# A change to a kernel

A Trainium2 kernel in Tile for eight cores. Each change is traced through the code before it is run; then its result is given, and at the end why.

## The inputs

From the reference program:

~~~python
kernel_name = 'mk_adaln_d1_jaxref_r8_c6b569'
~~~

The reference program's inputs, by name, type and shape, before any split over the cores:

~~~text
L0_attn_x: bfloat16 [16, 256, 256]
L0_attn_Wq: bfloat16 [256, 256]
L0_attn_bq: bfloat16 [256]
L0_attn_Wk: bfloat16 [256, 256]
L0_attn_bk: bfloat16 [256]
L0_attn_Wv: bfloat16 [256, 256]
L0_attn_bv: bfloat16 [256]
L0_attn_Wo: bfloat16 [256, 256]
L0_attn_bo: bfloat16 [256]
L0_attn_spiral_weight: bfloat16 [16]
L0_attn_helix_rotation: bfloat16 [256]
L0_ffn_gate_w: bfloat16 [256, 32]
L0_ffn_wg: bfloat16 [32, 256, 96]
L0_ffn_wu: bfloat16 [32, 256, 96]
L0_ffn_wd: bfloat16 [32, 96, 256]
L0_ffn_sg: bfloat16 [256, 192]
L0_ffn_su: bfloat16 [256, 192]
L0_ffn_sd: bfloat16 [192, 256]
L0_c: bfloat16 [16, 256]
L0_wmod: bfloat16 [256, 1536]
~~~

## The kernel

This version passes the check below.

~~~python
import numpy as np
import concourse.bass as bass
import concourse.tile as tile
from concourse import mybir
from concourse.kernels.custom_comms.mesh import tile_mesh_allgather_device
F32 = mybir.dt.float32
F16 = mybir.dt.float16
BF = mybir.dt.bfloat16
AF = mybir.ActivationFunctionType
ALU = mybir.AluOpType
AX = mybir.AxisListType
ET = mybir.EngineType
NB = 24
def input_shard_spec():
    return {
        "L0_attn_x": (("core_a", "core_b", "hbm"), None, None),
        "L0_c": (("core_a", "core_b", "hbm"), None),
    }
def _const16():
    ident = np.eye(128, dtype=np.float16)
    sel = np.zeros((128, 2, 128), np.float16)
    for e in range(2):
        for i in range(4):
            sel[32 * i + e, e, :] = 1
    ones = np.ones((128, 128), np.float16)
    mask = np.zeros((128, 2), np.float16)
    for e in range(2):
        mask[:, e] = (np.arange(128) // 16) % 2 == e
    return np.concatenate([ident, sel.reshape(128, 256), ones, mask], axis=1)
def kernel(tc, ins, outs):
    nc = tc.nc
    out = outs[0]
    g = {k.replace("L0_attn_", "").replace("L0_ffn_", "").replace("L0_", ""): v for k, v in ins.items()}
    c16_d = nc.inline_tensor(_const16(), name="c16")
    with (
        tc.sbuf_pool(name="sb", bufs=1) as P,
        tc.sbuf_pool(name="wk", bufs=2) as W,
        tc.psum_pool(name="ps", bufs=1) as PS,
        tc.manual_schedule(engines={ET.PE, ET.Activation, ET.DVE, ET.Pool, ET.SP}),
    ):
        xs = P.tile([128, 4, 256], BF, name="xs")
        cT = P.tile([128, 2, 2], BF, name="cT")
        wmod = P.tile([128, 2, 1536], BF, name="wmod")
        c16 = P.tile([128, 514], F16, name="c16")
        vec = P.tile([128, 6, 2], BF, name="vec")
        wnat = P.tile([128, 4, 2, 256], BF, name="wnat")
        wg = P.tile([128, 2, 32, 96], BF, name="wg")
        wu = P.tile([128, 2, 32, 96], BF, name="wu")
        wd = P.tile([128, 24, 256], BF, name="wd")
        gw = P.tile([128, 2, 32], BF, name="gw")
        sg = P.tile([128, 2, 192], BF, name="sg")
        su = P.tile([128, 2, 192], BF, name="su")
        sd = P.tile([96, 2, 256], BF, name="sd")
        x2d = g["x"].rearrange("b s d -> (b s) d").rearrange("(k p) d -> p k d", p=128)
        wm = g["wmod"].rearrange("(p j) n -> p j n", j=2)
        def wload(n, k):
            nc.sync.dma_start(out=wnat[:, n], in_=g[k].rearrange("(j p) d -> p j d", p=128))
        def vload(eng, n, k):
            eng.dma_start(out=vec[:, n], in_=g[k].rearrange("(j p) -> p j", p=128))
        nc.sync.dma_start(out=xs[:, 0:2], in_=x2d[:, 0:2])
        nc.scalar.dma_start(out=cT[:], in_=g["c"].rearrange("b (p j) -> p b j", j=2))
        nc.gpsimd.dma_start(out=c16[:], in_=c16_d[:])
        nc.scalar.dma_start(out=wmod[:, :, 0:512], in_=wm[:, :, 0:512])
        vload(nc.sync, 0, "helix_rotation")
        wload(0, "Wq")
        sp = g["spiral_weight"]
        for j in range(2):
            nc.gpsimd.dma_start(
                out=vec[:, 5, j:j + 1],
                in_=sp[8 * j:8 * j + 8].unsqueeze(1).to_broadcast([8, 16]),
            )
        wload(1, "Wk")
        vload(nc.sync, 1, "bq")
        vload(nc.sync, 2, "bk")
        wload(2, "Wv")
        nc.sync.dma_start(out=xs[:, 2:4], in_=x2d[:, 2:4])
        vload(nc.sync, 3, "bv")
        vload(nc.sync, 4, "bo")
        nc.sync.dma_start(out=wmod[:, :, 512:1536], in_=wm[:, :, 512:1536])
        wload(3, "Wo")
        for j in range(2):
            nc.sync.dma_start(out=wg[:, j], in_=g["wg"][:, 128 * j:128 * j + 128].rearrange("e p f -> p e f"))
            nc.sync.dma_start(out=wu[:, j], in_=g["wu"][:, 128 * j:128 * j + 128].rearrange("e p f -> p e f"))
        nc.sync.dma_start(out=gw[:], in_=g["gate_w"].rearrange("(j p) n -> p j n", p=128))
        nc.sync.dma_start(out=sg[:], in_=g["sg"].rearrange("(j p) n -> p j n", p=128))
        nc.sync.dma_start(out=su[:], in_=g["su"].rearrange("(j p) n -> p j n", p=128))
        nc.sync.dma_start(out=sd[:], in_=g["sd"].rearrange("(p j) n -> p j n", j=2))
        nc.sync.dma_start(out=wd[:], in_=g["wd"].rearrange("e f d -> (e f) d").rearrange("(p c) d -> p c d", c=24))
        ident = c16[:, 0:128]
        sel = c16[:, 128:384].rearrange("p (e k) -> p e k", e=2)
        ones = c16[:, 384:512]
        mask = c16[:, 512:514]
        nhalf = P.tile([128, 2], F32, name="nhalf")
        warm = P.tile([128, 2], F32, name="warm")
        csF = P.tile([128, 2, 2], F32, name="csF")
        csT = P.tile([128, 2, 2, 2], F16, name="csT")
        y = P.tile([128, 2], F32, name="y")
        yr = P.tile([128, 2], F32, name="yr")
        f = P.tile([128, 2], F32, name="f")
        fE = P.tile([128, 2, 2], F32, name="fE")
        fb = P.tile([128, 2, 2], F32, name="fb")
        b32 = P.tile([128, 4, 2], F32, name="b32")
        mod = P.tile([128, 6, 2, 2], F32, name="mod")
        mlo = P.tile([128, 6, 2, 2], F32, name="mlo")
        WT = P.tile([128, 3, 2, 256], BF, name="WT")
        gaWo = P.tile([128, 2, 2, 256], F16, name="gaWo")
        dgb = P.tile([128, 2, 3, 2, 128], F16, name="dgb")
        gbb = P.tile([128, 2, 256], F32, name="gbb")
        gabo = P.tile([128, 2, 2], F32, name="gabo")
        hT = P.tile([128, 2, 512], F16, name="hT")
        qT = P.tile([128, 2, 2, 2, 256], F16, name="qT")
        kT = P.tile([128, 2, 2, 256], F16, name="kT")
        Va = P.tile([128, 4, 16, 17], F16, name="Va")
        mn = P.tile([128, 2, 2, 2, 128], BF, name="mn")
        aT = P.tile([128, 2, 2, 256], F16, name="aT")
        x2 = P.tile([128, 4, 256], F32, name="x2")
        h2T = P.tile([128, 2, 512], F16, name="h2T")
        C = P.tile([128, 512], BF, name="C")
        ao = P.tile([128, 2, 2, 2, 8, 16], F16, name="ao")
        acB = P.tile([128, 13, 2, 256], BF, name="acB")
        yb = P.tile([128, 4, 256], BF, name="yb")
        allb = P.tile([128, 2, 8, 512], BF, name="allb")
        def pair(nm, *shape, dt=F32):
            t = PS.tile([128, 2048 // mybir.dt.size(dt)], dt, name=nm, tag="p", bufs=8)
            n = int(np.prod(shape))
            names = "abcd"[:len(shape)]
            return t[:, 0:n].rearrange("p (%s) -> p %s" % (" ".join(names), " ".join(names)), **dict(zip(names, shape)))
        nc.vector.memset(warm[:], 0.0)
        nc.gpsimd.memset(nhalf[:], -0.5)
        nc.vector.memset(mn[:], 0.0)
        nc.vector.memset(Va[:, :, :, 16:17], 1.0)
        nc.scalar.activation(warm[:], warm[:], AF.Silu)
        def ln1_stats(b):
            mv = W.tile([128, 2, 2], F32, name="mv1")
            for q in range(2):
                st = W.tile([128, 6], F32, name="st1")
                nc.vector.bn_stats(st[:], xs[:, 2 * b + q])
                nc.vector.bn_aggr(mv[:, q], st[:])
            ve = W.tile([128, 2], F32, name="ve1")
            rs = W.tile([128, 2], F32, name="rs1")
            nc.vector.tensor_scalar(ve[:], mv[:, :, 1], 1e-5, None, ALU.add)
            nc.gpsimd.tensor_tensor(rs[:], ve[:], nhalf[:], ALU.pow)
            return mv, rs
        def ln1_norm(b, mv, rs, eng):
            xh = W.tile([128, 2, 256], F16, name="xh")
            for q in range(2):
                eng.tensor_scalar(xh[:, q], xs[:, 2 * b + q], mv[:, q, 0:1], rs[:, q:q + 1], ALU.subtract, ALU.mult)
            return xh
        def ln1_T(b, xh, dve=False):
            hp = pair("hp", 2, 256, dt=F16)
            for j in range(2):
                for q in range(2):
                    nc.tensor.transpose(hp[:, j, 128 * q:128 * q + 128], xh[:, q, 128 * j:128 * j + 128], ident)
            for j in range(2):
                hb = hT[:, j, 256 * b:256 * b + 256]
                if dve and j == 1:
                    nc.vector.tensor_scalar(hb, hp[:, j], mod[:, 1, j, b:b + 1], mod[:, 0, j, b:b + 1], ALU.mult, ALU.add)
                else:
                    nc.scalar.activation(hb, hp[:, j], AF.Identity, bias=mod[:, 0, j, b:b + 1], scale=mod[:, 1, j, b:b + 1])
        def wT(n, copy):
            wp = pair("wp", 2, 256)
            for jd in range(2):
                for jo in range(2):
                    nc.tensor.matmul(wp[:, jd, 128 * jo:128 * jo + 128], lhsT=wnat[:, n, jo, 128 * jd:128 * jd + 128], rhs=ident, start=True, stop=True)
            copy(WT[:, n], wp)
        def proj(b, T, dve=False):
            hb = hT[:, :, 256 * b:256 * b + 256]
            qk = [pair("qk", 256) for n in range(2)]
            for n in range(2):
                for j in range(2):
                    nc.tensor.matmul(qk[n], lhsT=WT[:, n, j, 128 * T:128 * T + 128], rhs=hb[:, j], start=(j == 0), stop=(j == 1))
            nc.scalar.activation(qT[:, b, T, 0], qk[0], AF.Identity, bias=fb[:, 0, T:T + 1], scale=fE[:, 0, T:T + 1])
            if dve:
                nc.vector.tensor_scalar(qT[:, b, T, 1], qk[0], fE[:, 1, T:T + 1], fb[:, 1, T:T + 1], ALU.mult, ALU.add)
                nc.vector.tensor_scalar(kT[:, b, T], qk[1], b32[:, 1, T:T + 1], None, ALU.add)
            else:
                nc.scalar.activation(qT[:, b, T, 1], qk[0], AF.Identity, bias=fb[:, 1, T:T + 1], scale=fE[:, 1, T:T + 1])
                nc.scalar.activation(kT[:, b, T], qk[1], AF.Identity, bias=b32[:, 1, T:T + 1])
        def proj_v(b):
            vp = pair("vp", 2, 256)
            for k in range(2):
                for j in range(2):
                    nc.tensor.matmul(vp[:, k], lhsT=hT[:, j, 256 * b + 128 * k:256 * b + 128 * k + 128], rhs=WT[:, 2, j], start=(j == 0), stop=(j == 1))
            nc.scalar.copy(Va[:, 2 * b:2 * b + 2, :, 0:16], vp.rearrange("p k (h d) -> p k h d", h=16))
        def S(u, q):
            b, T = u // 2, u % 2
            s = [pair("s", 2, 256) for _ in range(4)]
            for e in range(2):
                for i in range(4):
                    nc.tensor.matmul(s[i][:, e], lhsT=qT[32 * i:32 * i + 32, b, T, e, 128 * q:128 * q + 128], rhs=kT[32 * i:32 * i + 32, b, T], start=True, stop=True)
            mq = mn[:, b, T, q].rearrange("p (i r) -> p i r", r=32)
            for h in range(4):
                nc.vector.tensor_reduce(mq[:, h, 0:2], s[h], axis=AX.X, op=ALU.max, negate=True)
        def M(u):
            b, T = u // 2, u % 2
            mtp = pair("mtp", 256)
            for q in range(2):
                nc.tensor.matmul(mtp[:, 128 * q:128 * q + 128], lhsT=mn[:, b, T, q], rhs=ident, start=True, stop=True)
            mT = W.tile([128, 256], BF, name="mT")
            nc.scalar.copy(mT[:], mtp)
            pT = W.tile([128, 2, 4, 2, 256], F16, name="pT")
            mps[u] = mT, pT
        mps = {}
        def St(u, kb):
            b, T = u // 2, u % 2
            mT, pT = mps[u]
            t = [pair("t", 2, 256) for _ in range(4)]
            for e in range(2):
                for i in range(4):
                    nc.tensor.matmul(t[i][:, e], lhsT=kT[32 * i:32 * i + 32, b, T, 128 * kb:128 * kb + 128], rhs=qT[32 * i:32 * i + 32, b, T, e], start=True, stop=False)
                for i in range(4):
                    nc.tensor.matmul(t[i][:, e], lhsT=sel[32 * i:32 * i + 32, e], rhs=mT[32 * i:32 * i + 32], start=False, stop=True)
            for h in range(4):
                nc.scalar.activation(pT[:, kb, h], t[h], AF.Exp)
        def AV(u):
            b, T = u // 2, u % 2
            pT = mps[u][1]
            av = pair("av", 2, 8, 17)
            for q in range(2):
                for i in range(4):
                    for e in range(2):
                        n = 2 * i + e
                        for kb in range(2):
                            nc.tensor.matmul(av[:, q, n], lhsT=pT[:, kb, i, e, 128 * q:128 * q + 128], rhs=Va[:, 2 * b + kb, 8 * T + n], start=(kb == 0), stop=(kb == 1))
            return av
        def norm(u, av):
            b, T = u // 2, u % 2
            rec = W.tile([128, 2, 8], F32, name="rec")
            nc.vector.reciprocal(rec[:], av[:, :, :, 16])
            nc.vector.tensor_tensor(ao[:, b, T], av[:, :, :, 0:16], rec[:].unsqueeze(3).to_broadcast([128, 2, 8, 16]), ALU.mult)
        def aoT(u):
            b, T = u // 2, u % 2
            ap = pair("ap", 256, dt=F16)
            for q in range(2):
                nc.tensor.transpose(ap[:, 128 * q:128 * q + 128], ao[:, b, T, q].rearrange("p h d -> p (h d)"), ident)
            nc.scalar.activation(aT[:, b, T], ap, AF.Identity, bias=b32[:, 2, T:T + 1])
        def outproj(b):
            xp = pair("xp", 2, 256)
            for q in range(2):
                nc.tensor.matmul(xp[:, q], lhsT=ident, rhs=xs[:, 2 * b + q], start=True, stop=False, skip_group_check=True)
                for jb in range(2):
                    nc.tensor.matmul(xp[:, q, 128 * jb:128 * jb + 128], lhsT=ones, rhs=dgb[:, b, 1, jb], start=False, stop=False, skip_group_check=True)
                for j in range(2):
                    nc.tensor.matmul(xp[:, q], lhsT=aT[:, b, j, 128 * q:128 * q + 128], rhs=gaWo[:, b, j], start=False, stop=(j == 1), skip_group_check=True)
            nc.scalar.copy(x2[:, 2 * b:2 * b + 2], xp)
        def ln2(b):
            mv = W.tile([128, 2, 2], F32, name="mv2")
            for q in range(2):
                st = W.tile([128, 6], F32, name="st2")
                nc.vector.bn_stats(st[:], x2[:, 2 * b + q])
                nc.vector.bn_aggr(mv[:, q], st[:])
            ve = W.tile([128, 2], F32, name="ve2")
            rs = W.tile([128, 2], F32, name="rs2")
            nc.vector.tensor_scalar(ve[:], mv[:, :, 1], 1e-5, None, ALU.add)
            nc.gpsimd.tensor_tensor(rs[:], ve[:], nhalf[:], ALU.pow)
            return mv, rs
        def ln2_norm(b, mv, rs):
            xh = W.tile([128, 2, 256], F16, name="xh2")
            for q in range(2):
                nc.vector.tensor_scalar(xh[:, q], x2[:, 2 * b + q], mv[:, q, 0:1], rs[:, q:q + 1], ALU.subtract, ALU.mult)
            return xh
        def h2(b, xh):
            hp = pair("hp2", 2, 256, dt=F16)
            for j in range(2):
                for q in range(2):
                    nc.tensor.transpose(hp[:, j, 128 * q:128 * q + 128], xh[:, q, 128 * j:128 * j + 128], ident)
            for j in range(2):
                nc.scalar.activation(h2T[:, j, 256 * b:256 * b + 256], hp[:, j], AF.Identity, bias=mod[:, 3, j, b:b + 1], scale=mod[:, 4, j, b:b + 1])
        def logits(b):
            lp = pair("lp", 64)
            for q in range(2):
                for j in range(2):
                    nc.tensor.matmul(lp[:, 32 * q:32 * q + 32], lhsT=h2T[:, j, 256 * b + 128 * q:256 * b + 128 * q + 128], rhs=gw[:, j], start=(j == 0), stop=(j == 1))
            sc = W.tile([128, 2, 32], F32, name="sc")
            nc.scalar.activation(sc[:].rearrange("p q e -> p (q e)"), lp, AF.Exp, scale=-1.0)
            return sc
        def route(b, sc):
            nc.vector.tensor_scalar(sc[:], sc[:], 1.0, None, ALU.add)
            nc.vector.reciprocal(sc[:], sc[:])
            top = W.tile([128, 2, 8], F32, name="top")
            wt = W.tile([128, 2, 32], F32, name="wt")
            den = W.tile([128, 2], F32, name="den")
            wx = W.tile([128, 2, 32, 4], F16, name="wx")
            for q in range(2):
                nc.vector.max(top[:, q], sc[:, q])
            for q in range(2):
                nc.vector.scalar_tensor_tensor(wt[:, q], sc[:, q], top[:, q, 5:6], sc[:, q], ALU.is_ge, ALU.mult, accum_out=den[:, q:q + 1])
            nc.vector.tensor_scalar(den[:], den[:], 1e-20, None, ALU.add)
            nc.vector.reciprocal(den[:], den[:])
            for q in range(2):
                nc.vector.tensor_scalar(wx[:, q], wt[:, q].unsqueeze(2).to_broadcast([128, 32, 4]), den[:, q:q + 1], None, ALU.mult)
            return wx
        def ctr(b, wx):
            cp = pair("cp", 256, dt=F16)
            for q in range(2):
                nc.tensor.transpose(cp[:, 128 * q:128 * q + 128], wx[:, q].rearrange("p e r -> p (e r)"), ident)
            nc.scalar.copy(C[:, 256 * b:256 * b + 256], cp)
        def gated(m):
            sgn = W.tile([128, 2, 2], F32, name="sgn")
            nc.vector.tensor_scalar(sgn[:], mod[:, m], 0.0, 2.0, ALU.is_ge, ALU.mult)
            nc.vector.scalar_tensor_tensor(mod[:, m], mod[:, m], -1.0, mod[:, m], ALU.mult, ALU.max)
            nc.vector.tensor_scalar(mod[:, m], mod[:, m], 0.25, None, ALU.max)
            nc.vector.scalar_tensor_tensor(mod[:, m], sgn[:], -1.0, mod[:, m], ALU.add, ALU.mult)
        def modcols(m0, m1):
            mp = pair("mp", 6, 2, 4)
            for m in range(m0, m1):
                for jb in range(2):
                    for j in range(2):
                        cols = wmod[:, j, 256 * m + 128 * jb:256 * m + 128 * jb + 128]
                        nc.tensor.matmul(mp[:, m, jb], lhsT=cols, rhs=csT[:, j].rearrange("p h b -> p (h b)"), start=(j == 0), stop=(j == 1))
            nc.vector.tensor_copy(mlo[:, m0:m1], mp[:, m0:m1, :, 2:4])
            nc.vector.tensor_tensor(mod[:, m0:m1], mp[:, m0:m1, :, 0:2], mlo[:, m0:m1], ALU.add)
        def diag(b, n, col):
            for jb in range(2):
                nc.gpsimd.tensor_scalar(dgb[:, b, n, jb], ident, col[:, jb, b:b + 1], None, ALU.mult)
        def gawo(b):
            wp = pair("wp", 2, 256)
            for jd in range(2):
                for jo in range(2):
                    nc.tensor.matmul(wp[:, jd, 128 * jo:128 * jo + 128], lhsT=wnat[:, 3, jo, 128 * jd:128 * jd + 128], rhs=dgb[:, b, 0, jo], start=True, stop=True)
            nc.scalar.copy(gaWo[:, b], wp)
        MAGIC = 1.5 * 2.0 ** 23
        mvA, rsA = ln1_stats(0)
        nc.scalar.activation(csF[:], cT[:].rearrange("p b j -> p j b"), AF.Silu)
        nc.vector.tensor_copy(csT[:, :, 0], csF[:])
        nc.vector.tensor_tensor(csT[:, :, 1], csF[:], csT[:, :, 0], ALU.subtract)
        nc.vector.tensor_scalar(y[:], vec[:, 0], 1.0 / np.pi, None, ALU.mult)
        nc.vector.tensor_scalar(yr[:], y[:], MAGIC, -MAGIC, ALU.add, ALU.add)
        nc.vector.tensor_tensor(y[:], y[:], yr[:], ALU.subtract)
        nc.vector.tensor_scalar(y[:], y[:], 0.4999999, -0.4999999, ALU.min, ALU.max)
        nc.scalar.activation(f[:], y[:], AF.Sin, scale=float(2 * np.pi))
        nc.scalar.activation(warm[:], f[:], AF.Exp)
        xhA = ln1_norm(0, mvA, rsA, nc.vector)
        wT(0, nc.vector.tensor_copy)
        modcols(0, 2)
        nc.vector.tensor_scalar(mod[:, 1], mod[:, 1], 1.0, None, ALU.add)
        ln1_T(0, xhA, True)
        wT(1, nc.scalar.copy)
        nc.vector.scalar_tensor_tensor(f[:], f[:], 0.125, vec[:, 5], ALU.mult, ALU.mult)
        nc.vector.tensor_copy(b32[:, 0:2], vec[:, 1:3])
        nc.vector.tensor_tensor(fE[:], f[:].unsqueeze(1).to_broadcast([128, 2, 2]), mask.unsqueeze(2).to_broadcast([128, 2, 2]), ALU.mult)
        nc.vector.tensor_tensor(fb[:], fE[:], b32[:, 0].unsqueeze(1).to_broadcast([128, 2, 2]), ALU.mult)
        proj(0, 0, True)
        proj(0, 1)
        S(0, 0)
        mvB, rsB = ln1_stats(1)
        xhB = ln1_norm(1, mvB, rsB, nc.vector)
        S(0, 1)
        ln1_T(1, xhB)
        wT(2, nc.scalar.copy)
        proj(1, 0)
        S(1, 0)
        proj(1, 1)
        proj_v(0)
        proj_v(1)
        modcols(2, 6)
        M(0)
        gated(2)
        nc.vector.tensor_copy(b32[:, 2:4], vec[:, 3:5])
        for b in range(2):
            nc.vector.tensor_tensor(gabo[:, :, b], mod[:, 2, :, b], b32[:, 3], ALU.mult)
        for b in range(2):
            diag(b, 0, mod[:, 2])
            diag(b, 1, gabo[:])
        gated(5)
        nc.vector.tensor_scalar(mod[:, 4], mod[:, 4], 1.0, None, ALU.add)
        diag(0, 2, mod[:, 5])
        diag(1, 2, mod[:, 5])
        St(0, 0)
        S(1, 1)
        St(0, 1)
        S(2, 0)
        M(1)
        gawo(0)
        St(1, 0)
        norm(0, AV(0))
        S(2, 1)
        St(1, 1)
        aoT(0)
        S(3, 0)
        M(2)
        gawo(1)
        St(2, 0)
        norm(1, AV(1))
        S(3, 1)
        St(2, 1)
        aoT(1)
        outproj(0)
        M(3)
        lA = ln2(0)
        xh2A = ln2_norm(0, *lA)
        St(3, 0)
        norm(2, AV(2))
        h2(0, xh2A)
        St(3, 1)
        aoT(2)
        scA = logits(0)
        wxA = route(0, scA)
        gp = pair("gp", 2, 256)
        for b in range(2):
            for jb in range(2):
                nc.tensor.matmul(gp[:, b, 128 * jb:128 * jb + 128], lhsT=ones, rhs=dgb[:, b, 2, jb], start=True, stop=True)
        nc.scalar.copy(gbb[:], gp)
        norm(3, AV(3))
        ctr(0, wxA)
        def block(b, n, fast=False):
            M_ = 96 if n == 0 else 128
            gu = [pair("gu", 2, 256) for _ in range(2)]
            for z, src, sh in ((0, wg, sg), (1, wu, su)):
                for k in range(2):
                    for j in range(2):
                        if n == 0:
                            lw = sh[:, j, k:192:2]
                        else:
                            lw = src[:, j].rearrange("p e f -> p (e f)")[:, 2 * n - 2 + k:3072:24]
                        nc.tensor.matmul(gu[z][0:M_, k], lhsT=lw, rhs=h2T[:, j, 256 * b:256 * b + 256], start=(j == 0), stop=(j == 1))
            si = W.tile([128, 2, 256], BF, name="si", bufs=3)
            ac = acB[:, n] if b == 1 else W.tile([128, 2, 256], BF, name="ac", bufs=4)[:]
            nc.scalar.activation(si[0:M_], gu[0][0:M_], AF.Silu)
            if n == 0:
                nc.vector.tensor_tensor(ac[0:M_], si[0:M_], gu[1][0:M_], ALU.mult)
            else:
                sj = W.tile([128, 2, 256], BF, name="sj", bufs=3)
                nc.vector.tensor_tensor(sj[:], si[:], gu[1], ALU.mult)
                eng = nc.vector if fast else nc.gpsimd
                eng.tensor_tensor(ac, sj[:], C[:, 256 * b:256 * b + 256].unsqueeze(1).to_broadcast([128, 2, 256]), ALU.mult)
            return ac, M_, n
        def down(ya, blk, qs):
            ac, M_, n = blk
            for k in range(2):
                rhs = sd[:, k] if n == 0 else wd[:, 2 * n - 2 + k]
                for q in qs:
                    nc.tensor.matmul(ya[:, q], lhsT=ac[0:M_, k, 128 * q:128 * q + 128], rhs=rhs, start=(n == 0 and k == 0 and q == 0), stop=(n == 12 and k == 1), skip_group_check=True)
        def final(b, q, ya, eng):
            tb = 2 * b + q
            tmp = W.tile([128, 256], F32, name="tmp")
            nc.vector.tensor_tensor(tmp[:], ya[:, q], gbb[:, b], ALU.mult)
            eng.tensor_tensor(yb[:, tb], tmp[:], x2[:, tb], ALU.add)
        def send(b):
            tile_mesh_allgather_device(tc, allb[:, b], yb[:, 2 * b:2 * b + 2].rearrange("p k d -> p (k d)"), "R p f -> S p R f", replica_groups=[list(range(8))])
            for r in range(8):
                nc.sync.dma_start(out=out[2 * r + b].rearrange("(k p) d -> p k d", p=128), in_=allb[:, b, r].rearrange("p (k d) -> p k d", k=2))
        ya = [pair("ya", 2, 256) for _ in range(2)]
        blks = []
        for n in range(13):
            blks.append(block(0, n))
            if n >= 2:
                down(ya[0], blks[n - 2], (0, 1))
            if n == 0:
                aoT(3)
            if n == 1:
                outproj(1)
                lB = ln2(1)
                xh2B = ln2_norm(1, *lB)
            if n == 3:
                h2(1, xh2B)
            if n == 4:
                scB = logits(1)
                wxB = route(1, scB)
            if n == 6:
                ctr(1, wxB)
        blkB = []
        for n in range(13):
            blkB.append(block(1, n, fast=n > 11))
            if n < 2:
                down(ya[0], blks[11 + n], (0, 1))
            else:
                down(ya[1], blkB[n - 2], (0,))
            if n == 2:
                for q in range(2):
                    final(0, q, ya[0], nc.gpsimd)
        for n in range(11, 13):
            down(ya[1], blkB[n], (0,))
        for n in range(13):
            down(ya[1], blkB[n], (1,))
        for q in range(2):
            final(1, q, ya[1], nc.vector)
        send(0)
        send(1)
~~~

## The check

Each version is built for the chip and then run in the instruction-level simulator with its race detector on. The run must end, and the outputs must be finite and agree with the reference within bounds. A version can fail by a data race, a semaphore race, a deadlock, NaN or inf, wrong values, a read of memory that it has not written, or a refusal by the build. The simulator fills memory that was never written with NaN and refuses most reads of bytes that still belong to an earlier tile. Tile gives a tile its slot at its first write; tiles of one tag take their slots in the order in which the code first writes them, while other ready work may be reordered; a deadlock over slots is found when the kernel is built. The race detector takes semaphore waits and drains, with what follows from them, as order. Queue order serves between TensorE's matmuls and transposes, except in the row-tile case below; on another engine it does not order a compute instruction's write after an earlier compute instruction's read, whatever the distance. It also counts as data races, when nothing orders them, two engines on one PSUM bank and 32-partition quadrant, reads included; two matmuls from different row tiles of one tiling mode into one bank and quadrant; and two Pool instructions in which different Q7 cores both read or both write the same 16 partitions, the cores being counted from each operand's start partition. A wait on an engine's compute instruction covers its earlier compute instructions. Most reads of SBUF or PSUM bytes last written under another tensor's name are refused, padding included.

## Change 1, to the kernel above

~~~diff
--- before.py
+++ after.py
@@ -127,6 +127,8 @@
             return t[:, 0:n].rearrange("p (%s) -> p %s" % (" ".join(names), " ".join(names)), **dict(zip(names, shape)))
         nc.vector.memset(warm[:], 0.0)
         nc.gpsimd.memset(nhalf[:], -0.5)
+        ebase = P.tile([128, 64], F32, name="ebase")
+        nc.gpsimd.memset(ebase[:], float(np.e))
         nc.vector.memset(mn[:], 0.0)
         nc.vector.memset(Va[:, :, :, 16:17], 1.0)
         nc.scalar.activation(warm[:], warm[:], AF.Silu)
@@ -165,14 +167,14 @@
             copy(WT[:, n], wp)
         def proj(b, T, dve=False):
             hb = hT[:, :, 256 * b:256 * b + 256]
-            qk = [pair("qk", 256) for n in range(2)]
-            for n in range(2):
+            qk = [pair("qk", 256) for n in range(3 if dve else 2)]
+            for t, n in zip(qk, (0, 0, 1) if dve else (0, 1)):
                 for j in range(2):
-                    nc.tensor.matmul(qk[n], lhsT=WT[:, n, j, 128 * T:128 * T + 128], rhs=hb[:, j], start=(j == 0), stop=(j == 1))
+                    nc.tensor.matmul(t, lhsT=WT[:, n, j, 128 * T:128 * T + 128], rhs=hb[:, j], start=(j == 0), stop=(j == 1))
             nc.scalar.activation(qT[:, b, T, 0], qk[0], AF.Identity, bias=fb[:, 0, T:T + 1], scale=fE[:, 0, T:T + 1])
             if dve:
-                nc.vector.tensor_scalar(qT[:, b, T, 1], qk[0], fE[:, 1, T:T + 1], fb[:, 1, T:T + 1], ALU.mult, ALU.add)
-                nc.vector.tensor_scalar(kT[:, b, T], qk[1], b32[:, 1, T:T + 1], None, ALU.add)
+                nc.vector.tensor_scalar(qT[:, b, T, 1], qk[1], fE[:, 1, T:T + 1], fb[:, 1, T:T + 1], ALU.mult, ALU.add)
+                nc.vector.tensor_scalar(kT[:, b, T], qk[2], b32[:, 1, T:T + 1], None, ALU.add)
             else:
                 nc.scalar.activation(qT[:, b, T, 1], qk[0], AF.Identity, bias=fb[:, 1, T:T + 1], scale=fE[:, 1, T:T + 1])
                 nc.scalar.activation(kT[:, b, T], qk[1], AF.Identity, bias=b32[:, 1, T:T + 1])
@@ -191,13 +193,13 @@
             mq = mn[:, b, T, q].rearrange("p (i r) -> p i r", r=32)
             for h in range(4):
                 nc.vector.tensor_reduce(mq[:, h, 0:2], s[h], axis=AX.X, op=ALU.max, negate=True)
-        def M(u):
+        def M(u, copy=nc.scalar.copy):
             b, T = u // 2, u % 2
             mtp = pair("mtp", 256)
             for q in range(2):
                 nc.tensor.matmul(mtp[:, 128 * q:128 * q + 128], lhsT=mn[:, b, T, q], rhs=ident, start=True, stop=True)
             mT = W.tile([128, 256], BF, name="mT")
-            nc.scalar.copy(mT[:], mtp)
+            copy(mT[:], mtp)
             pT = W.tile([128, 2, 4, 2, 256], F16, name="pT")
             mps[u] = mT, pT
         mps = {}
@@ -228,12 +230,15 @@
             rec = W.tile([128, 2, 8], F32, name="rec")
             nc.vector.reciprocal(rec[:], av[:, :, :, 16])
             nc.vector.tensor_tensor(ao[:, b, T], av[:, :, :, 0:16], rec[:].unsqueeze(3).to_broadcast([128, 2, 8, 16]), ALU.mult)
-        def aoT(u):
+        def aoT(u, dve=False):
             b, T = u // 2, u % 2
             ap = pair("ap", 256, dt=F16)
             for q in range(2):
                 nc.tensor.transpose(ap[:, 128 * q:128 * q + 128], ao[:, b, T, q].rearrange("p h d -> p (h d)"), ident)
-            nc.scalar.activation(aT[:, b, T], ap, AF.Identity, bias=b32[:, 2, T:T + 1])
+            if dve:
+                nc.vector.tensor_scalar(aT[:, b, T], ap, b32[:, 2, T:T + 1], None, ALU.add)
+            else:
+                nc.scalar.activation(aT[:, b, T], ap, AF.Identity, bias=b32[:, 2, T:T + 1])
         def outproj(b):
             xp = pair("xp", 2, 256)
             for q in range(2):
@@ -242,7 +247,7 @@
                     nc.tensor.matmul(xp[:, q, 128 * jb:128 * jb + 128], lhsT=ones, rhs=dgb[:, b, 1, jb], start=False, stop=False, skip_group_check=True)
                 for j in range(2):
                     nc.tensor.matmul(xp[:, q], lhsT=aT[:, b, j, 128 * q:128 * q + 128], rhs=gaWo[:, b, j], start=False, stop=(j == 1), skip_group_check=True)
-            nc.scalar.copy(x2[:, 2 * b:2 * b + 2], xp)
+            nc.vector.tensor_copy(x2[:, 2 * b:2 * b + 2], xp)
         def ln2(b):
             mv = W.tile([128, 2, 2], F32, name="mv2")
             for q in range(2):
@@ -271,12 +276,16 @@
             for q in range(2):
                 for j in range(2):
                     nc.tensor.matmul(lp[:, 32 * q:32 * q + 32], lhsT=h2T[:, j, 256 * b + 128 * q:256 * b + 128 * q + 128], rhs=gw[:, j], start=(j == 0), stop=(j == 1))
-            sc = W.tile([128, 2, 32], F32, name="sc")
-            nc.scalar.activation(sc[:].rearrange("p q e -> p (q e)"), lp, AF.Exp, scale=-1.0)
-            return sc
+            sc = W.tile([128, 64], F32, name="sc")
+            if b == 0:
+                nc.scalar.activation(sc[:], lp, AF.Exp, scale=-1.0)
+            else:
+                nc.vector.tensor_scalar(sc[:], lp, -1.0, None, ALU.mult)
+                nc.gpsimd.tensor_tensor(sc[:], ebase[:], sc[:], ALU.pow)
+            return sc[:].rearrange("p (q e) -> p q e", q=2)
         def route(b, sc):
-            nc.vector.tensor_scalar(sc[:], sc[:], 1.0, None, ALU.add)
-            nc.vector.reciprocal(sc[:], sc[:])
+            nc.vector.tensor_scalar(sc, sc, 1.0, None, ALU.add)
+            nc.vector.reciprocal(sc, sc)
             top = W.tile([128, 2, 8], F32, name="top")
             wt = W.tile([128, 2, 32], F32, name="wt")
             den = W.tile([128, 2], F32, name="den")
@@ -297,19 +306,25 @@
             nc.scalar.copy(C[:, 256 * b:256 * b + 256], cp)
         def gated(m):
             sgn = W.tile([128, 2, 2], F32, name="sgn")
-            nc.vector.tensor_scalar(sgn[:], mod[:, m], 0.0, 2.0, ALU.is_ge, ALU.mult)
-            nc.vector.scalar_tensor_tensor(mod[:, m], mod[:, m], -1.0, mod[:, m], ALU.mult, ALU.max)
-            nc.vector.tensor_scalar(mod[:, m], mod[:, m], 0.25, None, ALU.max)
-            nc.vector.scalar_tensor_tensor(mod[:, m], sgn[:], -1.0, mod[:, m], ALU.add, ALU.mult)
-        def modcols(m0, m1):
+            nc.gpsimd.tensor_scalar(sgn[:], mod[:, m], 0.0, 2.0, ALU.is_ge, ALU.mult)
+            nc.gpsimd.tensor_scalar(sgn[:], sgn[:], -1.0, None, ALU.add)
+            nc.gpsimd.tensor_tensor(mod[:, m], sgn[:], mod[:, m], ALU.mult)
+            nc.gpsimd.tensor_scalar(mod[:, m], mod[:, m], 0.25, None, ALU.max)
+            nc.gpsimd.tensor_tensor(mod[:, m], sgn[:], mod[:, m], ALU.mult)
+        def modcols(m0, m1, eng):
             mp = pair("mp", 6, 2, 4)
             for m in range(m0, m1):
                 for jb in range(2):
                     for j in range(2):
                         cols = wmod[:, j, 256 * m + 128 * jb:256 * m + 128 * jb + 128]
                         nc.tensor.matmul(mp[:, m, jb], lhsT=cols, rhs=csT[:, j].rearrange("p h b -> p (h b)"), start=(j == 0), stop=(j == 1))
-            nc.vector.tensor_copy(mlo[:, m0:m1], mp[:, m0:m1, :, 2:4])
-            nc.vector.tensor_tensor(mod[:, m0:m1], mp[:, m0:m1, :, 0:2], mlo[:, m0:m1], ALU.add)
+            if eng is nc.vector:
+                nc.vector.tensor_copy(mlo[:, m0:m1], mp[:, m0:m1, :, 2:4])
+                nc.vector.tensor_tensor(mod[:, m0:m1], mp[:, m0:m1, :, 0:2], mlo[:, m0:m1], ALU.add)
+            else:
+                mS = P.tile([128, 6, 2, 4], F32, name="mS")
+                nc.scalar.copy(mS[:, m0:m1], mp[:, m0:m1])
+                nc.gpsimd.tensor_tensor(mod[:, m0:m1], mS[:, m0:m1, :, 0:2], mS[:, m0:m1, :, 2:4], ALU.add)
         def diag(b, n, col):
             for jb in range(2):
                 nc.gpsimd.tensor_scalar(dgb[:, b, n, jb], ident, col[:, jb, b:b + 1], None, ALU.mult)
@@ -332,68 +347,68 @@
         nc.scalar.activation(warm[:], f[:], AF.Exp)
         xhA = ln1_norm(0, mvA, rsA, nc.vector)
         wT(0, nc.vector.tensor_copy)
-        modcols(0, 2)
+        modcols(0, 2, nc.vector)
         nc.vector.tensor_scalar(mod[:, 1], mod[:, 1], 1.0, None, ALU.add)
-        ln1_T(0, xhA, True)
-        wT(1, nc.scalar.copy)
         nc.vector.scalar_tensor_tensor(f[:], f[:], 0.125, vec[:, 5], ALU.mult, ALU.mult)
         nc.vector.tensor_copy(b32[:, 0:2], vec[:, 1:3])
         nc.vector.tensor_tensor(fE[:], f[:].unsqueeze(1).to_broadcast([128, 2, 2]), mask.unsqueeze(2).to_broadcast([128, 2, 2]), ALU.mult)
         nc.vector.tensor_tensor(fb[:], fE[:], b32[:, 0].unsqueeze(1).to_broadcast([128, 2, 2]), ALU.mult)
+        ln1_T(0, xhA, True)
+        wT(1, nc.scalar.copy)
+        mvB, rsB = ln1_stats(1)
         proj(0, 0, True)
         proj(0, 1)
+        xhB = ln1_norm(1, mvB, rsB, nc.vector)
         S(0, 0)
-        mvB, rsB = ln1_stats(1)
-        xhB = ln1_norm(1, mvB, rsB, nc.vector)
         S(0, 1)
         ln1_T(1, xhB)
         wT(2, nc.scalar.copy)
         proj(1, 0)
+        proj_v(0)
         S(1, 0)
         proj(1, 1)
-        proj_v(0)
         proj_v(1)
-        modcols(2, 6)
-        M(0)
+        modcols(2, 6, nc.gpsimd)
+        nc.gpsimd.tensor_copy(b32[:, 2:4], vec[:, 3:5])
         gated(2)
-        nc.vector.tensor_copy(b32[:, 2:4], vec[:, 3:5])
         for b in range(2):
-            nc.vector.tensor_tensor(gabo[:, :, b], mod[:, 2, :, b], b32[:, 3], ALU.mult)
+            nc.gpsimd.tensor_tensor(gabo[:, :, b], mod[:, 2, :, b], b32[:, 3], ALU.mult)
+        nc.gpsimd.tensor_scalar(mod[:, 4], mod[:, 4], 1.0, None, ALU.add)
         for b in range(2):
             diag(b, 0, mod[:, 2])
             diag(b, 1, gabo[:])
         gated(5)
-        nc.vector.tensor_scalar(mod[:, 4], mod[:, 4], 1.0, None, ALU.add)
         diag(0, 2, mod[:, 5])
         diag(1, 2, mod[:, 5])
+        M(0)
         St(0, 0)
         S(1, 1)
         St(0, 1)
         S(2, 0)
         M(1)
-        gawo(0)
         St(1, 0)
         norm(0, AV(0))
+        gawo(0)
         S(2, 1)
         St(1, 1)
         aoT(0)
         S(3, 0)
         M(2)
-        gawo(1)
         St(2, 0)
         norm(1, AV(1))
+        gawo(1)
         S(3, 1)
         St(2, 1)
-        aoT(1)
+        aoT(1, True)
+        M(3, nc.vector.tensor_copy)
+        St(3, 0)
         outproj(0)
-        M(3)
         lA = ln2(0)
+        norm(2, AV(2))
         xh2A = ln2_norm(0, *lA)
-        St(3, 0)
-        norm(2, AV(2))
+        St(3, 1)
+        aoT(2, True)
         h2(0, xh2A)
-        St(3, 1)
-        aoT(2)
         scA = logits(0)
         wxA = route(0, scA)
         gp = pair("gp", 2, 256)
@@ -401,9 +416,7 @@
             for jb in range(2):
                 nc.tensor.matmul(gp[:, b, 128 * jb:128 * jb + 128], lhsT=ones, rhs=dgb[:, b, 2, jb], start=True, stop=True)
         nc.scalar.copy(gbb[:], gp)
-        norm(3, AV(3))
-        ctr(0, wxA)
-        def block(b, n, fast=False):
+        def block(b, n, fast=False, hold=False):
             M_ = 96 if n == 0 else 128
             gu = [pair("gu", 2, 256) for _ in range(2)]
             for z, src, sh in ((0, wg, sg), (1, wu, su)):
@@ -420,10 +433,15 @@
             if n == 0:
                 nc.vector.tensor_tensor(ac[0:M_], si[0:M_], gu[1][0:M_], ALU.mult)
             else:
-                sj = W.tile([128, 2, 256], BF, name="sj", bufs=3)
+                sj = W.tile([128, 2, 256], BF, name="sj", bufs=4)
                 nc.vector.tensor_tensor(sj[:], si[:], gu[1], ALU.mult)
-                eng = nc.vector if fast else nc.gpsimd
-                eng.tensor_tensor(ac, sj[:], C[:, 256 * b:256 * b + 256].unsqueeze(1).to_broadcast([128, 2, 256]), ALU.mult)
+                def cmul():
+                    eng = nc.vector if fast else nc.gpsimd
+                    eng.tensor_tensor(ac, sj[:], C[:, 256 * b:256 * b + 256].unsqueeze(1).to_broadcast([128, 2, 256]), ALU.mult)
+                if hold:
+                    held.append(cmul)
+                else:
+                    cmul()
             return ac, M_, n
         def down(ya, blk, qs):
             ac, M_, n = blk
@@ -442,22 +460,30 @@
                 nc.sync.dma_start(out=out[2 * r + b].rearrange("(k p) d -> p k d", p=128), in_=allb[:, b, r].rearrange("p (k d) -> p k d", k=2))
         ya = [pair("ya", 2, 256) for _ in range(2)]
         blks = []
+        held = []
         for n in range(13):
-            blks.append(block(0, n))
+            blks.append(block(0, n, hold=n < 2))
             if n >= 2:
                 down(ya[0], blks[n - 2], (0, 1))
             if n == 0:
-                aoT(3)
+                a3 = AV(3)
+                norm(3, a3)
             if n == 1:
+                ctr(0, wxA)
+                while held:
+                    held.pop(0)()
+                aoT(3, True)
+            if n == 2:
                 outproj(1)
                 lB = ln2(1)
                 xh2B = ln2_norm(1, *lB)
-            if n == 3:
+            if n == 4:
                 h2(1, xh2B)
-            if n == 4:
+            if n == 5:
                 scB = logits(1)
+            if n == 6:
                 wxB = route(1, scB)
-            if n == 6:
+            if n == 8:
                 ctr(1, wxB)
         blkB = []
         for n in range(13):
~~~

### Trace

1. Hunks in diff order.
- New `ebase` [128,64] F32 in `P`, filled by a Pool memset.
- `proj`: with `dve` three `qk` PSUM tiles (tag "p", 8 slots) instead of two; the DVE reads move to `qk[1]` and `qk[2]`.
- `M(u, copy=...)`, `aoT(u, dve)`: the evacuation engine is selectable.
- `outproj`: the `x2` evacuation moves to DVE.
- `logits`: `sc` becomes flat [128,64]; b=1 uses a DVE negate and a Pool pow. `route` takes an AP.
- `gated`: five Pool operations. `modcols(..., eng)`: the Pool branch goes through `mS` [128,6,2,4].
- Main sequence: `fE`/`fb`, `ln1_stats(1)`, `ln1_norm(1)`, `proj_v(0)`, `M(0)`, `gawo`, `outproj(0)`, `M(3)`, `aoT`, `AV(3)` and `ctr(0)` move.
- `block(..., hold)`: deferred `cmul`; `sj` has 4 buffers. In the b=0 loop, `outproj(1)`, `h2(1)`, `logits(1)`, `route(1)` and `ctr(1)` run later.

2. `ebase`. `nc.gpsimd.memset(ebase[:], float(np.e))` writes all 64 columns. The only reader is `nc.gpsimd.tensor_tensor(sc[:], ebase[:], sc[:], ALU.pow)`, which reads all 64. The passing `tensor_tensor(rs, ve, nhalf, pow)` gives ve^-0.5, so in0 is the base, and here the result is e^(-logit). Output over in1 is elementwise at identical addresses, on the same cores. The pow operands are SBUF only, because `lp` is first taken out by `nc.vector.tensor_scalar(sc[:], lp, -1.0, None, ALU.mult)`. The Trainium skill says that GpSimd cannot touch PSUM (PSUM page), and this form respects that.

3. `proj` pairing. With `dve`, zip(qk, (0,0,1)) makes tile 0 = q, tile 1 = q again, tile 2 = k. Each is a start/stop pair over j in its own bank. ACT reads `qk[0]`, and DVE reads `qk[1]` with fE/fb and `qk[2]` with b32[:,1]. Without `dve`, (0,1) gives q,k as before. Only `proj(0, 0, True)` takes the first path. All 256 columns read are written. Giving the two engines separate banks also takes away a shared-bank read.

4. `fE`/`fb` now precede `ln1_T(0)`. They need `f` (Sin, earlier), `vec[:,5]`, `vec[:,1:3]` and `mask`, all loaded by earlier DMAs. The in-place write to `f` follows the ACT read into `warm`; that is a tracked WAR, and no engine waits on something later in the code. `ln1_stats(1)` reads xs[:,2:4], whose DMA is issued in the prologue. Tag "mv1" holds two tiles, A and B, in two slots. `st1` rotates after each `bn_aggr`. `xh` A is slot 0 and B slot 1.

5. `modcols(2, 6, nc.gpsimd)`. Does Pool read PSUM? No: `nc.scalar.copy(mS[:, m0:m1], mp[:, m0:m1])` evacuates m=2..5, all eight columns of each m, and Pool adds 0:2 and 2:4 of `mS`. PE wrote exactly m=2..5 with jb 0,1 and four columns (h,b). `mS` is created once, because the other call takes the DVE branch. No unwritten word is read. That a P tile is created after W tiles is a plain tag with its own slot; 192 bytes, so growth is small.

6. `gated` arithmetic. sgn = 2·(mod≥0), then minus 1 gives ±1. sgn·mod = |mod|; max 0.25; times sgn. For mod = -0.1: sgn -1, 0.1, 0.25, -0.25; the old code gives (0-1)·0.25 = -0.25. For mod = 0: both give 0.25. Equal. All operands start at partition 0, so each Q7 core keeps its own sixteen partitions. The skill's warning about consecutive Pool instructions (GPSIMD page) concerns partitions another core wrote, which does not occur here.

7. Pool tail of the modulation. `b32[:,2:4]` is copied before `gabo` reads b32[:,3]; `mod[:,4]` gets its +1 before `h2(0)`; `diag(b,1)` reads `gabo` after both b columns are written. `gated(5)` precedes the `diag(...,2,...)` calls. Slices of `mod` used by ACT in `ln1_T(1)` are 0 and 1, already final. `aoT(0)` reads b32[:,2] later.

8. W slots for attention. `mT`/`pT` have two slots. M(2) first writes `mT` after St(0,1), the last reader of mT 0. St(2,0) first writes pT 2, after AV(0). M(3) writes mT 3 after St(1,1). St(3,0) writes pT 3 into the slot of pT 1, after AV(1). AV(2) comes after St(3,0) but reads the other slot. AV(3), inside n=0, reads pT 3, with no later pT written. Closed.

9. PSUM slots under 8 buffers. Could the late AV(3), or `ya`, form a cycle? Each function reads its own tiles before the next allocates. At n=0: two `gu`, then `av`, read by `norm(3, a3)` at once. At n=2: block takes two, ya[0] one, `xp` one. In B: ya[0], ya[1] and two `gu`. The most in one burst is 4 for S or St. Every release is by an instruction earlier in program order than the next demand, so program order itself is a schedule and no cycle exists.

10. `outproj(0)` follows aoT(0), aoT(1,True), gawo(0), gawo(1) and the diags, so aT[:,0], gaWo[:,0] and dgb[:,0,1] are ready. `outproj(1)` at n=2 follows aoT(2) and aoT(3, True) at n=1. The DVE evacuation reads one full bank, both q, and `ln2` reads x2 on the same engine with Tile's dependency. `aoT` DVE form: fp16 PSUM input, SBUF output, one PSUM input; legal by the skill's PSUM page. `M(3, nc.vector.tensor_copy)` keeps argument order (out, in).

11. Held multiplication. `hold=n < 2`: n=0 goes to the shared branch and appends nothing. n=1 appends one closure with its own `ac`, `sj`, `b=0`, `fast=False`; each call has fresh locals. `held` is bound before the first call. At n=1, `ctr(0, wxA)` writes C[:,0:256], then the pop reads it. `down(ya[0], blks[1])` is issued at n=3. Late binding of `n` does not matter, since `cmul` does not use it. sj 1 is read before sj 2 is written; ac 0..3 rotate through four slots, with ac 0 read at n=2 before block 4 writes. Nothing reads C before it is written.

12. Second-half timings. h2(1) at 4, logits at 5, route at 6, ctr at 8, all before block(1,0) and block(1,1). `scB` lives from 5 to 6 in a two-slot tag. `route` indexes an AP "p q e" by q, shape [128,32], the same bytes as before; `reciprocal(sc, sc)` is unchanged. For `max` and `is_ge` the same sc is used on both sides, so the six choices stay consistent.

13. PSUM sharing: the touched banks each have one reader engine (`mp` in the Pool branch ACT, `xp` DVE, `lp` for b=1 DVE, `ap` one of the two), each after PE's stop. `hp` for `ln1_T(0)` still has ACT and DVE, and Tile serialises same-bank pairs.

14. Weighing. No fault was met. The riskiest new access is the deferred read of `C` and `sj` in `cmul`; it is closed by `ctr(0, wxA)` directly ahead of `held.pop(0)()`, with `down` of that block only at n=3. Next is Pool's pow for b=1, closed by the DVE evacuation into `sc`. Residual doubt is the late `mS` tile and the accuracy of pow near a routing tie. The forecast is that the version passes.

Verdict before the run: it passes the check (chance of passing: 88 in 100).

### Result

The version passed the check.

## Why change 1 passed

A near version read memory that it had not written, or went out of bounds:

~~~text
concourse.bass_interp.WorkerFailure: Worker process crashed during simulation: 1 (exit code 1), 2 (exit code 1), 3 (exit code 1), 4 (exit code 1), 5 (exit code 1), 6 (exit code 1), 7 (exit code 1), 8 (exit code 1)
Worker 1 raised RuntimeError: Attempt to read data for sbuf tensor C_169 (id: 44) accessed memory that's uninitialized
(The other workers' errors are in this exception's `raised`, and on stderr.)
~~~

From that version to this one:

~~~diff
--- before.py
+++ after.py
@@ -417,5 +417,5 @@
                 nc.tensor.matmul(gp[:, b, 128 * jb:128 * jb + 128], lhsT=ones, rhs=dgb[:, b, 2, jb], start=True, stop=True)
         nc.scalar.copy(gbb[:], gp)
-        def block(b, n, fast=False):
+        def block(b, n, fast=False, hold=False):
             M_ = 96 if n == 0 else 128
             gu = [pair("gu", 2, 256) for _ in range(2)]
@@ -434,8 +434,13 @@
                 nc.vector.tensor_tensor(ac[0:M_], si[0:M_], gu[1][0:M_], ALU.mult)
             else:
-                sj = W.tile([128, 2, 256], BF, name="sj", bufs=3)
+                sj = W.tile([128, 2, 256], BF, name="sj", bufs=4)
                 nc.vector.tensor_tensor(sj[:], si[:], gu[1], ALU.mult)
-                eng = nc.vector if fast else nc.gpsimd
-                eng.tensor_tensor(ac, sj[:], C[:, 256 * b:256 * b + 256].unsqueeze(1).to_broadcast([128, 2, 256]), ALU.mult)
+                def cmul():
+                    eng = nc.vector if fast else nc.gpsimd
+                    eng.tensor_tensor(ac, sj[:], C[:, 256 * b:256 * b + 256].unsqueeze(1).to_broadcast([128, 2, 256]), ALU.mult)
+                if hold:
+                    held.append(cmul)
+                else:
+                    cmul()
             return ac, M_, n
         def down(ya, blk, qs):
@@ -456,6 +461,7 @@
         ya = [pair("ya", 2, 256) for _ in range(2)]
         blks = []
+        held = []
         for n in range(13):
-            blks.append(block(0, n))
+            blks.append(block(0, n, hold=n < 2))
             if n >= 2:
                 down(ya[0], blks[n - 2], (0, 1))
@@ -465,4 +471,6 @@
             if n == 1:
                 ctr(0, wxA)
+                while held:
+                    held.pop(0)()
                 aoT(3, True)
             if n == 2:
~~~

The easiest place to break is the first routed block, `block(0, 1)`. Its last multiplication reads `C[:, 256 * b:256 * b + 256]`, while this change moves `ctr(0, wxA)`, which writes those columns, to after the block call at n = 1. With `hold=n < 2`, `cmul` is appended to `held` instead of being issued. After `ctr(0, wxA)` has issued `nc.scalar.copy(C[:, 256 * b:256 * b + 256], cp)`, `held.pop(0)()` issues the multiplication. The write of these columns of `C` therefore comes first in traced order, and Tile makes the multiplication depend on it. The result is first used by `down(ya[0], blks[n - 2], (0, 1))` at n = 3, and block 0 never reads `C`.

The near version issued `eng.tensor_tensor(ac, sj[:], C[...]...)` inside the block, ahead of `ctr(0, wxA)`. Its message names `sbuf tensor C_169` as uninitialized, which fits that read. The instruction itself is not named, but `block(0, 1)` is the only call there that reads `C` before any write of `C`. The rule comes from the message and from the code order: a read traced before its only writer gets no dependency on it. Columns 256 to 511 are safe because `ctr(1, wxB)` at n = 8 precedes every `block(1, n)`.

On a chip. No chip run of this version is shown, and a pass in the simulator leaves that open.

The trace in hindsight. Step 11 decided it: it follows the deferred `cmul` to `ctr(0, wxA)` and on to `down` at n = 3. Step 9 is false in "Each function reads its own tiles before the next allocates" and "Every release is by an instruction earlier in program order than the next demand". `ya[0]` is first written at n = 2 of the first loop and released by `final(0, q, ya[0], nc.gpsimd)` at n = 2 of the second, with many tiles taken in between. The true ground is the count: with `ya[0]`, `ya[1]` and two `gu` live, four of eight slots are held. The pass settles the doubts in step 14 about the late `mS` tile and, for these inputs, the accuracy of pow.

To carry over. When a change moves the writer of a shared tile later past a helper that reads it, trace the first call of that helper in code order, and check that any deferred closure is issued after the writer and before its result is used.
